# Rebalancing work between the engines in the pipelined conv-attention kernel: row-gate scaling, row sums, ScalarE and Pool trip order, and DMA row order

A Trainium2 kernel in raw Bass, reviewed for correctness before it was run.

## The reference

~~~python
import numpy as np
import jax
import jax.numpy as jnp
def _softmax(x, axis=-1):
    return jax.nn.softmax(x, axis=axis)
def _gelu(x):
    return jax.nn.gelu(x, approximate=True)
def _silu(x):
    return jax.nn.silu(x)
def _sigmoid(x):
    return jax.nn.sigmoid(x)
def _layernorm(x, axis=-1, eps=1e-5):
    m = jnp.mean(x, axis=axis, keepdims=True)
    v = jnp.var(x, axis=axis, keepdims=True)
    return (x - m) / jnp.sqrt(v + eps)
def _scatter_add(tgt, idx, src, axis=0):
    return tgt.at[idx].add(src)
def _segment_sum(src, seg, n):
    return jax.ops.segment_sum(src, seg, n)
kernel_name = 'mk_conv_preact_d1_conv_nchw512_a931c7'
def setup_inputs(seed: int = 0):
    np.random.seed(seed)
    _w = jnp.asarray
    def _rec_inputs():
        import jax
        import jax.numpy as jnp
        _gk = jax.random.key(seed)
        x = -7.109e-05 + 0.9999 * jax.random.normal(jax.random.fold_in(_gk, 1), (8, 512, 128, 128), jnp.float32)
        return x
    x = _rec_inputs()
    def _L0_conv_setup():
        import jax, jax.numpy as jnp
        import numpy as np
        GROUPS = 32
        C = 512
        CG = C // GROUPS
        B, H, W = (8, 128, 128)
        EPS = 1e-05
        def _gn(x, w, b):
            m = jnp.mean(x, axis=(2, 3), keepdims=True)
            v = jnp.mean((x - m) ** 2, axis=(2, 3), keepdims=True)
            xn = (x - m) * jax.lax.rsqrt(v + EPS)
            return xn * w[None, :, None, None] + b[None, :, None, None]
        def _conv1x1(x, w, b):
            return jnp.einsum('nchw,oc->nohw', x, w) + b[None, :, None, None]
        key = jax.random.key(seed)
        ks = jax.random.split(key, 12)
        s = lambda k, shape: jax.random.normal(k, shape, dtype=jnp.float32) * 0.05
        return {'x': jax.random.normal(ks[0], (B, C, H, W), dtype=jnp.float32), 'w_cc': s(ks[1], (CG, 2 * CG)), 'b_cc': s(ks[2], (CG,)), 'gn1_w': jnp.ones((CG,), jnp.float32), 'gn1_b': jnp.zeros((CG,), jnp.float32), 'w_s1': s(ks[3], (CG, CG)), 'b_s1': s(ks[4], (CG,)), 'w_ph': s(ks[5], (CG, CG)), 'b_ph': s(ks[6], (CG,)), 'w_pw': s(ks[7], (CG, CG)), 'b_pw': s(ks[8], (CG,)), 'w_s3': s(ks[9], (CG, CG, 3, 3)), 'b_s3': s(ks[10], (CG,)), 'gn2_w': jnp.ones((CG,), jnp.float32), 'gn2_b': jnp.zeros((CG,), jnp.float32)}
    _L0_conv_all = _L0_conv_setup()
    _L0_conv_in = {k: v for k, v in _L0_conv_all.items() if k in ('w_cc', 'b_cc', 'gn1_w', 'gn1_b', 'w_s1', 'b_s1', 'w_ph', 'b_ph', 'w_pw', 'b_pw', 'w_s3', 'b_s3', 'gn2_w', 'gn2_b', )}
    del _L0_conv_all
    return {
        "x": x,
        "L0_conv_w_cc": _L0_conv_in["w_cc"],
        "L0_conv_b_cc": _L0_conv_in["b_cc"],
        "L0_conv_gn1_w": _L0_conv_in["gn1_w"],
        "L0_conv_gn1_b": _L0_conv_in["gn1_b"],
        "L0_conv_w_s1": _L0_conv_in["w_s1"],
        "L0_conv_b_s1": _L0_conv_in["b_s1"],
        "L0_conv_w_ph": _L0_conv_in["w_ph"],
        "L0_conv_b_ph": _L0_conv_in["b_ph"],
        "L0_conv_w_pw": _L0_conv_in["w_pw"],
        "L0_conv_b_pw": _L0_conv_in["b_pw"],
        "L0_conv_w_s3": _L0_conv_in["w_s3"],
        "L0_conv_b_s3": _L0_conv_in["b_s3"],
        "L0_conv_gn2_w": _L0_conv_in["gn2_w"],
        "L0_conv_gn2_b": _L0_conv_in["gn2_b"],
    }
def reference(x, L0_conv_w_cc, L0_conv_b_cc, L0_conv_gn1_w, L0_conv_gn1_b, L0_conv_w_s1, L0_conv_b_s1, L0_conv_w_ph, L0_conv_b_ph, L0_conv_w_pw, L0_conv_b_pw, L0_conv_w_s3, L0_conv_b_s3, L0_conv_gn2_w, L0_conv_gn2_b):
    import jax
    import jax.numpy as jnp
    def _L0_conv_ref(x, w_cc, b_cc, gn1_w, gn1_b, w_s1, b_s1, w_ph, b_ph, w_pw, b_pw, w_s3, b_s3, gn2_w, gn2_b):
        import jax, jax.numpy as jnp
        import numpy as np
        GROUPS = 32
        C = 512
        CG = C // GROUPS
        B, H, W = (8, 128, 128)
        EPS = 1e-05
        def _gn(x, w, b):
            m = jnp.mean(x, axis=(2, 3), keepdims=True)
            v = jnp.mean((x - m) ** 2, axis=(2, 3), keepdims=True)
            xn = (x - m) * jax.lax.rsqrt(v + EPS)
            return xn * w[None, :, None, None] + b[None, :, None, None]
        def _conv1x1(x, w, b):
            return jnp.einsum('nchw,oc->nohw', x, w) + b[None, :, None, None]
        b, c, h, w = x.shape
        gx = x.reshape(b * GROUPS, c // GROUPS, h, w)
        gap = jnp.mean(gx, axis=(2, 3), keepdims=True)
        gmp = jnp.max(gx, axis=(2, 3), keepdims=True)
        ch = _conv1x1(jnp.concatenate([gap, gmp], axis=1), w_cc, b_cc)
        channel_weight = jax.nn.sigmoid(_gn(ch, gn1_w, gn1_b))
        x_h = jnp.mean(gx, axis=3, keepdims=True)
        x_w = jnp.mean(gx, axis=2, keepdims=True).transpose(0, 1, 3, 2)
        hw = _conv1x1(jnp.concatenate([x_h, x_w], axis=2), w_s1, b_s1)
        xh, xw = (hw[:, :, :h], hw[:, :, h:])
        pos_h = jax.nn.sigmoid(_conv1x1(xh, w_ph, b_ph))
        pos_w = jax.nn.sigmoid(_conv1x1(xw.transpose(0, 1, 3, 2), w_pw, b_pw))
        sx = gx * pos_h * pos_w
        sx = jax.lax.conv_general_dilated(sx, w_s3, (1, 1), 'SAME', dimension_numbers=('NCHW', 'OIHW', 'NCHW')) + b_s3[None, :, None, None]
        spatial_weight = jax.nn.sigmoid(_gn(sx, gn2_w, gn2_b))
        out = gx * (channel_weight * spatial_weight)
        return out.reshape(b, c, h, w)
    def _gn(v, G=32, eps=1e-5):
        B_, C_, H_, W_ = v.shape
        g = v.reshape(B_, G, C_ // G, H_, W_)
        m = jnp.mean(g, axis=(2, 3, 4), keepdims=True)
        s = jnp.var(g, axis=(2, 3, 4), keepdims=True)
        return ((g - m) / jnp.sqrt(s + eps)).reshape(v.shape)
    def _ln_c(v, eps=1e-6):
        m = jnp.mean(v, axis=1, keepdims=True)
        s = jnp.var(v, axis=1, keepdims=True)
        return (v - m) / jnp.sqrt(s + eps)
    def _ln_t(v, eps=1e-5):
        m = jnp.mean(v, axis=-1, keepdims=True)
        s = jnp.var(v, axis=-1, keepdims=True)
        return (v - m) / jnp.sqrt(s + eps)
    def _to_tokens(v):
        B_, C_, H_, W_ = v.shape
        return v.reshape(B_, C_, H_ * W_).transpose(0, 2, 1)
    def _from_tokens(t, like):
        B_, C_, H_, W_ = like.shape
        return t.transpose(0, 2, 1).reshape(B_, C_, H_, W_)
    x = x + _L0_conv_ref(_gn(x), L0_conv_w_cc, L0_conv_b_cc, L0_conv_gn1_w, L0_conv_gn1_b, L0_conv_w_s1, L0_conv_b_s1, L0_conv_w_ph, L0_conv_b_ph, L0_conv_w_pw, L0_conv_b_pw, L0_conv_w_s3, L0_conv_b_s3, L0_conv_gn2_w, L0_conv_gn2_b)
    return x
_drawn_inputs = setup_inputs
def setup_inputs(seed=0):
    import zlib
    import numpy as np
    out = dict(_drawn_inputs(seed))
    spreads = {'L0_conv_gn1_w': (1.0, 0.2),
     'L0_conv_gn1_b': (0.0, 0.8),
     'L0_conv_gn2_w': (1.0, 0.6),
     'L0_conv_gn2_b': (0.0, 0.8)}
    factors = {'L0_conv_w_s1': 22.983,
     'L0_conv_b_s1': 8.0,
     'L0_conv_w_ph': 8.0,
     'L0_conv_b_ph': 8.0,
     'L0_conv_w_pw': 8.0,
     'L0_conv_b_pw': 8.0,
     'L0_conv_b_s3': 64.0}
    for name, (base, spread) in spreads.items():
        noise = np.random.default_rng([zlib.crc32(name.encode()), seed]).standard_normal(out[name].shape)
        drawn = base * np.exp(spread * noise) if base else spread * noise
        out[name] = jnp.asarray(drawn.astype(out[name].dtype))
    for name, factor in factors.items():
        out[name] = (out[name] * factor).astype(out[name].dtype)
    return out
~~~

## The kernel before

This version passed the check below.

~~~python
from contextlib import ExitStack
import concourse.bass as bass
from concourse import mybir
F32 = mybir.dt.float32
BF16 = mybir.dt.bfloat16
ALU = mybir.AluOpType
ACT = mybir.ActivationFunctionType
AX_X = mybir.AxisListType.X
P = 128
N, C, HT, W = 8, 512, 128, 128
CG = 16
RB = P // CG
NB = HT // RB
GROUPS = N * C // CG
PIX = HT * W
WP = W + 2
UNITS = GROUPS // 2
XS = 6
EPS = 1e-5
KW = 3
BB = 4
BANKS = NB // BB
PAIRS = RB // 2
QUAD = 2 * CG
ROW_TILE = P // 2
W_LOADS = 3
PER = XS
LATE = BANKS + 1 + 2 * RB
def conv_attention(nc, x, by_channel, same_channel, row_masks, out):
    x_g = x.rearrange("n (g c) (b r) w -> (n g) r c b w", c=CG, r=RB)
    out_g = out.rearrange("n (g c) (b r) w -> (n g) r c b w", c=CG, r=RB)
    with ExitStack() as ctx:
        def sb(name, shape, dt=F32):
            return ctx.enter_context(nc.sbuf_tensor(name, shape, dt))
        def psum(name, shape):
            return ctx.enter_context(nc.psum_tensor(name, shape, F32))
        def sem(name):
            return ctx.enter_context(nc.semaphore(name))
        xt = sb("xt", [P, XS, 2, NB, W])
        gated = sb("gated", [P, 2, 2, NB + 2, WP])
        sp_buf = sb("sp_buf", [P, 4, NB, W])
        junk = sb("junk", [P, 3, NB * W], BF16)
        weights = sb("weights", [P, by_channel.shape[1]])
        masks = sb("masks", [P, 3, RB])
        mask_pix = sb("mask_pix", [P, RB])
        W_conv = sb("W_conv", [P, KW, P])
        w_part = sb("w_part", [P, 2, KW, P])
        W_s1h = sb("W_s1h", [P, P])
        W_s1w = sb("W_s1w", [P, P])
        W_rows = sb("W_rows", [P, P])
        W_cols = sb("W_cols", [P, P])
        b_pos = sb("b_pos", [P, 2])
        W_ph = sb("W_ph", [P, P])
        W_pw = sb("W_pw", [P, P])
        W_gap = sb("W_gap", [P, P])
        W_gmp = sb("W_gmp", [P, P])
        W_gap_m = sb("W_gap_m", [P, P])
        W_ch_m = sb("W_ch_m", [P, P])
        M_all = sb("M_all", [P, P])
        M_chan = sb("M_chan", [P, P])
        S_chan = sb("S_chan", [P, P])
        sums = sb("sums", [P, 2, 2, NB])
        fold8 = sb("fold8", [P, 2, 8, W])
        fold4 = sb("fold4", [P, 2, 4, W])
        W_rows_m = sb("W_rows_m", [P, P])
        W_cols_m = sb("W_cols_m", [P, P])
        mx = sb("mx", [P, 2, 2])
        all_in = sb("all_in", [P, XS, 4])
        late_in = sb("late_in", [P, 2, LATE])
        early_in = sb("early_in", [P, 2, 1 + BANKS])
        gmx = sb("gmx", [P, 2, 2])
        negm = sb("negm", [P, XS, 2])
        var_e = sb("var_e", [P, 2, 4])
        rstd = sb("rstd", [P, XS, 4])
        gate_h = sb("gate_h", [P, 2, 2, NB])
        gate_hr = sb("gate_hr", [P, 2, 2, NB])
        gate_w = sb("gate_w", [P, 2, 2, W])
        ch = sb("ch", [P, 4, 2])
        cgate = sb("cgate", [P, 2, 2])
        kfac = sb("kfac", [P, XS, 2])
        consts = sb("consts", [P, 8])
        share2 = sb("share2", [P, 4, BANKS])
        negm2 = sb("negm2", [P, 4])
        var2_e = sb("var2_e", [P, 4])
        rstd2 = sb("rstd2", [P, 4])
        scale2 = sb("scale2", [P, 4])
        bias2 = sb("bias2", [P, 4])
        conv_ps = psum("conv_ps", [P, BANKS, BB, W])
        norm_ps = psum("norm_ps", [P, 512])
        pos_ps = psum("pos_ps", [P, 512])
        gn2_ps = psum("gn2_ps", [P, 512])
        cw_ps = psum("cw_ps", [P, 512])
        w_in = sem("w_in")
        w_dve = sem("w_dve")
        w_pe = sem("w_pe")
        w_pool = sem("w_pool")
        x_in = [[sem(f"x_in{s}{j}") for j in range(2)] for s in range(XS)]
        stored = [sem(f"stored{s}") for s in range(4)]
        sums_done = sem("sums_done")
        tot_done = sem("tot_done")
        mx_done = sem("mx_done")
        mxx_done = sem("mxx_done")
        all_mm = sem("all_mm")
        negm_done = sem("negm_done")
        sq_done = sem("sq_done")
        var_done = sem("var_done")
        rstd_done = sem("rstd_done")
        fold8_done = sem("fold8_done")
        fold4_done = sem("fold4_done")
        pos_mm = sem("pos_mm")
        gates_done = sem("gates_done")
        ghr_done = sem("ghr_done")
        gp_done = sem("gp_done")
        mod_done = sem("mod_done")
        conv_mm = sem("conv_mm")
        evac = sem("evac")
        bank_free = sem("bank_free")
        upper_mm = sem("upper_mm")
        upper_ready = sem("upper_ready")
        late_mm = sem("late_mm")
        early_mm = sem("early_mm")
        negm2_done = sem("negm2_done")
        sq2_done = sem("sq2_done")
        var2_done = sem("var2_done")
        rstd2_done = sem("rstd2_done")
        aff2 = sem("aff2")
        sig2 = sem("sig2")
        fin_a = sem("fin_a")
        final = sem("final")
        gmx_done = sem("gmx_done")
        ch_mm = sem("ch_mm")
        ch_var = sem("ch_var")
        ch_norm = sem("ch_norm")
        cgate_done = sem("cgate_done")
        kfac_done = sem("kfac_done")
        def row_partitions(r):
            at = QUAD * (r // 2) + r % 2
            return slice(at, QUAD * (r // 2 + 1), 2)
        def later(n, first):
            return not isinstance(n, int) or n >= first
        def real(u):
            return not isinstance(u, int) or 0 <= u < UNITS
        def turns(eng, body):
            first, last = 1, (UNITS - 4) // PER
            for t in range(1 - XS, first * PER):
                body(t, t % PER, t // PER)
            with eng.Fori(first, last) as turn:
                for q in range(PER):
                    body(turn * PER + q, q, turn)
            for t in range(last * PER, UNITS + 1):
                body(t, t % PER, t // PER)
        def loads(k, q, d):
            return 16 * RB * (k + (q + d) // XS + 1)
        ends = [0]
        for k in (2 * CG, KW * 3 * CG, CG, CG, CG, len(_VECS)):
            ends.append(ends[-1] + k)
        wcc_rep, wconv_rep, ws1_rep, wph_rep, wpw_rep, vec = [
            weights[:, i:e] for i, e in zip(ends[:-1], ends[1:])]
        wcc_rep = wcc_rep.rearrange("p (s o) -> p s o", s=2)
        wconv_rep = wconv_rep.rearrange("p (kw kh o) -> p kw kh o", kw=KW, kh=3)
        V = {n: vec[:, i:i + 1] for i, n in enumerate(_VECS)}
        LATE_MEAN2 = slice(0, BANKS)
        LATE_VAR2 = slice(BANKS, BANKS + 1)
        MAXIMA = slice(BANKS + 1, LATE)
        EARLY_VAR2 = slice(2, 3)
        EARLY_MEAN2 = slice(3, 3 + BANKS)
        def after_late(t):
            return t + 4
        block = ctx.enter_context(nc.Block())
        @block.sync
        def _(sp):
            sp.dma_start(weights[:, :], by_channel).then_inc(w_in, 16)
            sp.dma_start(S_chan[:, :], same_channel).then_inc(w_in, 16)
            sp.dma_start(masks[:], row_masks).then_inc(w_in, 16)
            def body(t, q, k):
                def group(rows, n):
                    size = CG * PIX
                    at = n * size if isinstance(n, int) else sp.snap(n * size)
                    first = rows[0, 0]
                    return [bass.AP(tensor=first.tensor, offset=at + r * W, ap=[list(d) for d in first.ap])
                            for r in range(RB)]
                def load(v, vs, j):
                    if real(v):
                        come = group(x_g, 2 * v + j)
                        if later(v, XS):
                            sp.wait_ge(final, 2 * (v - XS) + j + 1)
                        for r in range(RB):
                            sp.dma_start(xt[row_partitions(r), vs, j], come[r]).then_inc(x_in[vs][j], 16)
                def store(u, s, j):
                    if real(u):
                        g = 2 * (s % 2) + j
                        to = group(out_g, 2 * u + j)
                        sp.wait_ge(final, 2 * u + j + 1)
                        for r in range(RB):
                            sp.dma_start(to[r], sp_buf[row_partitions(r), g]).then_inc(stored[g], 16)
                store(t - 1, (q - 1) % XS, 0)
                store(t - 1, (q - 1) % XS, 1)
                load(t + XS - 1, (q + XS - 1) % XS, 0)
                load(t + XS - 1, (q + XS - 1) % XS, 1)
            turns(sp, body)
            for g in range(4):
                sp.wait_ge(stored[g], 16 * RB * (GROUPS // 4))
        @block.gpsimd
        def _(pool):
            nc.gpsimd.memset(M_all[:, :], 1.0 / (CG * PIX)).then_inc(w_pool, 1)
            nc.gpsimd.memset(consts[:, 0:4], -0.5).then_inc(w_pool, 1)
            nc.gpsimd.memset(consts[:, 4:8], EPS).then_inc(w_pool, 1)
            nc.gpsimd.memset(var_e[:], 1.0).then_inc(w_pool, 1)
            nc.gpsimd.memset(all_in[:], 0.0).then_inc(w_pool, 1)
            nc.gpsimd.memset(late_in[:], 0.0).then_inc(w_pool, 1)
            pool.wait_ge(w_pool, 6)
            pool.wait_ge(w_in, 16 * W_LOADS)
            def rstd2_power(u, s, j):
                g = 2 * (s % 2) + j
                n = 2 * u + j
                pool.wait_ge(var2_done, n + 1)
                if later(n, 4):
                    pool.wait_ge(aff2, 2 * (n - 3))
                nc.gpsimd.tensor_tensor(rstd2[:, g:g + 1], var2_e[:, g:g + 1], consts[:, 0:1],
                                        ALU.pow).then_inc(rstd2_done, 1)
            def gate_products(u, s, j):
                d = s % 2
                if j == 0:
                    pool.wait_ge(ghr_done, u + 1)
                    pool.wait_ge(gates_done, 4 * u + 4)
                if later(u, 2):
                    pool.wait_ge(conv_mm, 8 * (u - 2) + 4 * (j + 1))
                nc.gpsimd.tensor_tensor(gated[:, d, j, 1:1 + NB, 1:1 + W],
                                        gate_w[:, d, j].unsqueeze(1).to_broadcast([P, NB, W]),
                                        gate_hr[:, d, j].unsqueeze(2).to_broadcast([P, NB, W]),
                                        ALU.mult).then_inc(gp_done, 1)
            def rstd_power(u, s):
                if real(u):
                    pool.wait_ge(var_done, u + 1)
                if real(u - 1):
                    pool.wait_ge(ch_var, 6 * (u - 1) + 6)
                if later(u, XS):
                    pool.wait_ge(final, 2 * (u - XS) + 2)
                first = 0 if real(u) else 2
                nc.gpsimd.tensor_tensor(rstd[:, s, first:4], var_e[:, s % 2, first:4], consts[:, first:4],
                                        ALU.pow).then_inc(rstd_done, 1)
            def end_factor(u, s):
                pool.wait_ge(cgate_done, u + 1)
                if later(u, XS):
                    pool.wait_ge(final, 2 * (u - XS) + 2)
                nc.gpsimd.tensor_tensor(kfac[:, s], cgate[:, s % 2], rstd[:, s, 0:2], ALU.mult).then_inc(kfac_done, 1)
            def body(t, q, k):
                a, sa = t + 1, (q + 1) % XS
                b, sb_ = t - 1, (q - 1) % XS
                c, sc = t + 2, (q + 2) % XS
                if real(a):
                    gate_products(a, sa, 0)
                    gate_products(a, sa, 1)
                if real(b):
                    rstd2_power(b, sb_, 0)
                if real(t):
                    end_factor(t, q)
                if real(b):
                    rstd2_power(b, sb_, 1)
                if real(c) or real(a):
                    rstd_power(c, sc)
            turns(pool, body)
        @block.scalar
        def _(act):
            act.wait_ge(w_in, 16 * W_LOADS)
            act.wait_ge(w_pool, 6)
            def evacuate(u, s, n):
                j, k = n // BANKS, n % BANKS
                g = 2 * (s % 2) + j
                act.wait_ge(conv_mm, 8 * u + n + 1)
                if k == 0:
                    if later(u, 2):
                        act.wait_ge(stored[g], 8 * RB * (u - s % 2))
                sums2 = late_in[:, s % 2, k:k + 1] if j == 0 else early_in[:, s % 2, 1 + k:2 + k]
                nc.scalar.activation(sp_buf[:, g, k * BB:(k + 1) * BB], conv_ps[:, k], ACT.Identity,
                                     bias=V["b_s3"], accum_out=sums2).then_inc(evac, 1)
            def square2(u, s, j):
                g = 2 * (s % 2) + j
                n = 2 * u + j
                if j == 0:
                    act.wait_ge(late_mm, after_late(u))
                    sums2 = gn2_ps[:, LATE_MEAN2]
                else:
                    act.wait_ge(early_mm, u + 1)
                    sums2 = cw_ps[:, EARLY_MEAN2]
                if later(n, 4):
                    act.wait_ge(sig2, n - 3)
                nc.scalar.activation(share2[:, g], sums2, ACT.Copy, scale=-1.0,
                                     accum_out=negm2[:, g:g + 1]).then_inc(negm2_done, 1)
                act.wait_ge(negm2_done, n + 1)
                act.wait_ge(evac, BANKS * (n + 1))
                if later(n, 1):
                    act.wait_ge(sq2_done, n)
                squares = early_in[:, s % 2, 0:1] if j == 0 else late_in[:, (s + 1) % 2, BANKS:BANKS + 1]
                nc.scalar.activation(junk[:, 2], sp_buf[:, g].rearrange("p b w -> p (b w)"), ACT.Square,
                                     bias=negm2[:, g:g + 1], accum_out=squares).then_inc(sq2_done, 1)
            def variance2(u, s, j):
                g = 2 * (s % 2) + j
                n = 2 * u + j
                if j == 0:
                    act.wait_ge(early_mm, u + 1)
                    squares2 = cw_ps[:, EARLY_VAR2]
                else:
                    act.wait_ge(late_mm, after_late(u + 1))
                    squares2 = gn2_ps[:, LATE_VAR2]
                if later(n, 4):
                    act.wait_ge(rstd2_done, n - 3)
                nc.scalar.activation(var2_e[:, g:g + 1], squares2, ACT.Identity,
                                     bias=consts[:, 4:5]).then_inc(var2_done, 1)
            def spatial_gate(u, s, j):
                g = 2 * (s % 2) + j
                n = 2 * u + j
                act.wait_ge(rstd2_done, n + 1)
                if later(n, 4):
                    act.wait_ge(sig2, n - 3)
                nc.scalar.activation(scale2[:, g:g + 1], rstd2[:, g:g + 1], ACT.Copy,
                                     scale=V["gn2_w"]).then_inc(aff2, 1)
                act.wait_ge(aff2, 2 * n + 1)
                nc.scalar.activation(bias2[:, g:g + 1], negm2[:, g:g + 1], ACT.Identity,
                                     scale=scale2[:, g:g + 1], bias=V["gn2_b"]).then_inc(aff2, 1)
                act.wait_ge(aff2, 2 * n + 2)
                act.wait_ge(sq2_done, n + 1)
                flat = sp_buf[:, g].rearrange("p b w -> p (b w)")
                nc.scalar.activation(flat, flat, ACT.Sigmoid, scale=scale2[:, g:g + 1],
                                     bias=bias2[:, g:g + 1]).then_inc(sig2, 1)
            def square1(u, s, j, come):
                if j == 0:
                    act.wait_ge(negm_done, u + 1)
                act.wait_ge(x_in[s][j], come)
                if later(u, 1):
                    act.wait_ge(sq_done, 2 * u + j - 1)
                nc.scalar.activation(junk[:, j], xt[:, s, j].rearrange("p b w -> p (b w)"), ACT.Square,
                                     bias=negm[:, s, j:j + 1], accum_out=all_in[:, (s + 1) % XS, j:j + 1]).then_inc(sq_done, 1)
            def gates(u, s):
                d = s % 2
                pos = pos_ps[:, 0:2 * (NB + W)].rearrange("p (j n) -> p j n", j=2)
                act.wait_ge(pos_mm, u + 1)
                act.wait_ge(rstd_done, u + 1)
                for j in range(2):
                    nc.scalar.activation(gate_h[:, d, j], pos[:, j, 0:NB], ACT.Sigmoid,
                                         scale=rstd[:, s, j:j + 1], bias=b_pos[:, 0:1]).then_inc(gates_done, 1)
                if later(u, 2):
                    act.wait_ge(gp_done, 2 * (u - 1))
                for j in range(2):
                    nc.scalar.activation(gate_w[:, d, j], pos[:, j, NB:NB + W], ACT.Sigmoid,
                                         scale=rstd[:, s, j:j + 1], bias=b_pos[:, 1:2]).then_inc(gates_done, 1)
            def channel_variance(u, s):
                act.wait_ge(ch_mm, u + 1)
                if later(u, 1):
                    act.wait_ge(cgate_done, u)
                for j in range(2):
                    nc.scalar.activation(ch[:, 0, j:j + 1], cw_ps[:, j:j + 1], ACT.Identity,
                                         scale=rstd[:, s, j:j + 1], bias=V["b_cc"]).then_inc(ch_var, 1)
                for j in range(2):
                    act.wait_ge(ch_var, 6 * u + j + 1)
                    nc.scalar.activation(ch[:, 1, j:j + 1], ch[:, 0, j:j + 1], ACT.Identity, scale=-1.0,
                                         bias=ch[:, 0, j:j + 1]).then_inc(ch_var, 1)
                act.wait_ge(ch_var, 6 * u + 4)
                nc.scalar.activation(ch[:, 2], ch[:, 1], ACT.Square).then_inc(ch_var, 1)
                act.wait_ge(ch_var, 6 * u + 5)
                if later(u, 1):
                    act.wait_ge(rstd_done, u)
                nc.scalar.activation(var_e[:, (s + 1) % 2, 2:4], ch[:, 2], ACT.Identity,
                                     bias=consts[:, 4:5]).then_inc(ch_var, 1)
            def channel_gate(u, s):
                act.wait_ge(rstd_done, u + 2)
                for j in range(2):
                    nc.scalar.activation(ch[:, 3, j:j + 1], ch[:, 1, j:j + 1], ACT.Copy,
                                         scale=rstd[:, (s + 1) % XS, 2 + j:3 + j]).then_inc(ch_norm, 1)
                act.wait_ge(ch_norm, 2 * u + 2)
                if later(u, 2):
                    act.wait_ge(kfac_done, u - 1)
                nc.scalar.activation(cgate[:, s % 2], ch[:, 3], ACT.Sigmoid, scale=V["gn1_w"],
                                     bias=V["gn1_b"]).then_inc(cgate_done, 1)
            def body(t, q, k):
                a, sa = t + 1, (q + 1) % XS
                b, sb_ = t - 1, (q - 1) % XS
                c, sc = t + 2, (q + 2) % XS
                if real(b):
                    evacuate(b, sb_, 7)
                if real(a):
                    gates(a, sa)
                if real(t):
                    channel_gate(t, q)
                if real(c):
                    square1(c, sc, 0, loads(k, q, 2))
                if real(t):
                    evacuate(t, q, 0)
                if real(c):
                    square1(c, sc, 1, loads(k, q, 2))
                if real(t):
                    evacuate(t, q, 1)
                if real(b):
                    variance2(b, sb_, 0)
                    square2(b, sb_, 1)
                if real(t):
                    evacuate(t, q, 2)
                if real(b):
                    spatial_gate(b, sb_, 0)
                if real(t):
                    evacuate(t, q, 3)
                    evacuate(t, q, 4)
                if real(a):
                    channel_variance(a, sa)
                if real(t):
                    evacuate(t, q, 5)
                if real(b):
                    variance2(b, sb_, 1)
                if real(t):
                    square2(t, q, 0)
                if real(b):
                    spatial_gate(b, sb_, 1)
                if real(t):
                    evacuate(t, q, 6)
            turns(act, body)
        @block.vector
        def _(dve):
            made = [0]
            def link(ins):
                made[0] += 1
                ins.then_inc(w_dve, 1)
                dve.wait_ge(w_dve, made[0])
            dve.wait_ge(w_in, 16 * W_LOADS)
            def expand(dst, rep, mask):
                by_row = mask.rearrange("p (q t) -> p q t", t=2)
                for pair in range(PAIRS):
                    link(nc.vector.tensor_tensor(
                        dst[:, QUAD * pair:QUAD * (pair + 1)].rearrange("p (o t) -> p o t", t=2),
                        rep.unsqueeze(2).to_broadcast([P, CG, 2]),
                        by_row[:, pair].unsqueeze(1).to_broadcast([P, CG, 2]), ALU.mult))
            for kw in range(KW):
                expand(W_conv[:, kw], wconv_rep[:, kw, 1], masks[:, 1])
                for i, kh in enumerate((0, 2)):
                    expand(w_part[:, i, kw], wconv_rep[:, kw, kh], masks[:, kh])
                    link(nc.vector.tensor_tensor(W_conv[:, kw], W_conv[:, kw], w_part[:, i, kw], ALU.add))
            expand(W_s1h[:, :], ws1_rep[:, :], masks[:, 1])
            expand(W_ph[:, :], wph_rep[:, :], masks[:, 1])
            expand(W_pw[:, :], wpw_rep[:, :], masks[:, 1])
            expand(W_gmp[:, :], wcc_rep[:, 1], masks[:, 1])
            for dst, rep in ((W_s1w, ws1_rep[:, :]), (W_gap, wcc_rep[:, 0])):
                for pair in range(PAIRS):
                    link(nc.vector.tensor_scalar(
                        dst[:, QUAD * pair:QUAD * (pair + 1)].rearrange("p (o t) -> p o t", t=2),
                        rep.unsqueeze(2).to_broadcast([P, CG, 2]), 1.0 / RB, None, ALU.mult))
            link(nc.vector.tensor_tensor(W_ch_m[:, :], W_gap[:, :], W_gmp[:, :], ALU.add))
            link(nc.vector.tensor_scalar(W_gap_m[:, :], W_gap[:, :], 1.0 / (NB * W), None, ALU.mult))
            link(nc.vector.tensor_scalar(M_chan[:, :], S_chan[:, :], 1.0 / PIX, None, ALU.mult))
            link(nc.vector.tensor_scalar(mask_pix[:, :], masks[:, 1], float(PIX), None, ALU.mult))
            dve.wait_ge(w_pe, 1)
            link(nc.vector.tensor_copy(W_rows_m[:, :], pos_ps[:, 0:P]))
            link(nc.vector.tensor_copy(W_cols_m[:, :], pos_ps[:, P:2 * P]))
            link(nc.vector.tensor_scalar(W_rows[:, :], pos_ps[:, 0:P], 1.0 / W, None, ALU.mult))
            link(nc.vector.tensor_scalar(W_cols[:, :], pos_ps[:, P:2 * P], 1.0 / NB, None, ALU.mult))
            link(nc.vector.tensor_tensor(W_gap_m[:, :], W_gap_m[:, :], norm_ps[:, 0:P], ALU.subtract))
            link(nc.vector.tensor_tensor(b_pos[:, :], pos_ps[:, 2 * P:2 * P + 2], vec[:, 4:6], ALU.add))
            link(nc.vector.memset(gated[:].rearrange("p s j b w -> p (s j b w)"), 0.0))
            def gate_x(u, s, j):
                g = 2 * (s % 2) + j
                n = 2 * u + j
                flat = sp_buf[:, g].rearrange("p b w -> p (b w)")
                dve.wait_ge(sig2, n + 1)
                nc.vector.scalar_tensor_tensor(flat, xt[:, s, j].rearrange("p b w -> p (b w)"), negm[:, s, j:j + 1],
                                               flat, ALU.add, ALU.mult).then_inc(fin_a, 1)
            def add_x(u, s, j):
                g = 2 * (s % 2) + j
                n = 2 * u + j
                flat = sp_buf[:, g].rearrange("p b w -> p (b w)")
                dve.wait_ge(fin_a, n + 1)
                dve.wait_ge(kfac_done, u + 1)
                nc.vector.scalar_tensor_tensor(flat, flat, kfac[:, s, j:j + 1],
                                               xt[:, s, j].rearrange("p b w -> p (b w)"),
                                               ALU.mult, ALU.add).then_inc(final, 1)
            def fold_columns(u, s):
                if later(u, 1):
                    dve.wait_ge(fold4_done, u)
                nc.vector.tensor_tensor(fold8[:], xt[:, s, :, 0:8], xt[:, s, :, 8:16], ALU.add).then_inc(fold8_done, 1)
                dve.wait_ge(fold8_done, u + 1)
                if later(u, 1):
                    dve.wait_ge(pos_mm, u)
                nc.vector.tensor_tensor(fold4[:], fold8[:, :, 0:4], fold8[:, :, 4:8], ALU.add).then_inc(fold4_done, 1)
            def row_sums(u, s, j, come):
                dve.wait_ge(x_in[s][j], come)
                if later(u, 2):
                    dve.wait_ge(pos_mm, u - 1)
                nc.vector.tensor_reduce(sums[:, s % 2, j], xt[:, s, j], AX_X, ALU.add).then_inc(sums_done, 1)
            def totals(u, s):
                dve.wait_ge(sums_done, 2 * u + 2)
                if later(u, XS):
                    dve.wait_ge(ch_mm, u - XS + 1)
                nc.vector.tensor_reduce(all_in[:, s, 2:4], sums[:, s % 2], AX_X, ALU.add).then_inc(tot_done, 1)
            def maxima(u, s):
                if later(u, 1):
                    dve.wait_ge(mxx_done, u)
                nc.vector.tensor_reduce(mx[:, s % 2], xt[:, s].rearrange("p j b w -> p j (b w)"), AX_X,
                                        ALU.max).then_inc(mx_done, 1)
                dve.wait_ge(mx_done, u + 1)
                if later(u, 2):
                    dve.wait_ge(late_mm, after_late(u - 5))
                nc.vector.tensor_tensor(late_in[:, (s + 1) % 2, MAXIMA].rearrange("p (j r) -> p j r", j=2),
                                        mx[:, s % 2].unsqueeze(2).to_broadcast([P, 2, RB]),
                                        mask_pix[:, :].unsqueeze(1).to_broadcast([P, 2, RB]),
                                        ALU.mult).then_inc(mxx_done, 1)
            def channel_maxima(u, s):
                dve.wait_ge(late_mm, after_late(u - 3))
                if real(u - 4):
                    dve.wait_ge(var2_done, 2 * (u - 4) + 2)
                if real(u - 3):
                    dve.wait_ge(negm2_done, 2 * (u - 3) + 1)
                if later(u, 2):
                    dve.wait_ge(ch_mm, u - 1)
                nc.vector.tensor_reduce(gmx[:, s % 2], gn2_ps[:, MAXIMA].rearrange("p (j r) -> p j r", j=2),
                                        AX_X, ALU.max).then_inc(gmx_done, 1)
            def variance1(u, s):
                dve.wait_ge(all_mm, u + 2)
                if later(u, 2):
                    dve.wait_ge(rstd_done, u - 1)
                nc.vector.tensor_scalar(var_e[:, s % 2, 0:2], norm_ps[:, 0:2], EPS, None, ALU.add).then_inc(var_done, 1)
            def mean1(u, s):
                dve.wait_ge(all_mm, u + 1)
                if later(u, XS):
                    dve.wait_ge(final, 2 * (u - XS) + 2)
                nc.vector.tensor_scalar(negm[:, s], norm_ps[:, 2:4], -1.0, None, ALU.mult).then_inc(negm_done, 1)
            def scaled_row_gate(u, s):
                dve.wait_ge(gates_done, 4 * u + 4)
                dve.wait_ge(rstd_done, u + 1)
                if later(u, 2):
                    dve.wait_ge(gp_done, 2 * (u - 1))
                nc.vector.tensor_tensor(gate_hr[:, s % 2], gate_h[:, s % 2],
                                        rstd[:, s, 0:2].unsqueeze(2).to_broadcast([P, 2, NB]),
                                        ALU.mult).then_inc(ghr_done, 1)
            def modulate(u, s, j):
                dve.wait_ge(gp_done, 2 * u + j + 1)
                inner = gated[:, s % 2, j, 1:1 + NB, 1:1 + W]
                nc.vector.scalar_tensor_tensor(inner, xt[:, s, j], negm[:, s, j:j + 1], inner,
                                               ALU.add, ALU.mult).then_inc(mod_done, 1)
            def body(t, q, k):
                a, sa = t + 1, (q + 1) % XS
                b, sb_ = t - 1, (q - 1) % XS
                c, sc = t + 2, (q + 2) % XS
                e, se = t + 3, (q + 3) % XS
                if real(e):
                    row_sums(e, se, 0, loads(k, q, 3))
                if real(a):
                    scaled_row_gate(a, sa)
                if real(e):
                    row_sums(e, se, 1, loads(k, q, 3))
                    totals(e, se)
                if real(c):
                    channel_maxima(c, sc)
                if real(e):
                    maxima(e, se)
                if real(a):
                    modulate(a, sa, 0)
                    modulate(a, sa, 1)
                if real(b):
                    gate_x(b, sb_, 0)
                    add_x(b, sb_, 0)
                if real(c):
                    variance1(c, sc)
                if real(e):
                    mean1(e, se)
                    fold_columns(e, se)
                if real(b):
                    gate_x(b, sb_, 1)
                    add_x(b, sb_, 1)
            turns(dve, body)
        @block.tensor
        def _(pe):
            pe.wait_ge(w_dve, 70)
            pe.wait_ge(w_pool, 6)
            nc.tensor.matmul(norm_ps[:, 0:P], M_all[:, :], W_ch_m[:, :], start=True, stop=True)
            nc.tensor.matmul(pos_ps[:, 0:P], W_s1h[:, :], W_ph[:, :], start=True, stop=True)
            nc.tensor.matmul(pos_ps[:, P:2 * P], W_s1w[:, :], W_pw[:, :], start=True, stop=True)
            nc.tensor.matmul(pos_ps[:, 2 * P:2 * P + 1], W_ph[:, :], V["b_s1"], start=True, stop=True)
            nc.tensor.matmul(pos_ps[:, 2 * P + 1:2 * P + 2], W_pw[:, :], V["b_s1"], start=True,
                             stop=True).then_inc(w_pe, 1)
            pe.wait_ge(w_dve, 77)
            pos = pos_ps[:, 0:2 * (NB + W)].rearrange("p (j n) -> p j n", j=2)
            def mm(ps, lhsT, rhs, start=True, stop=True):
                return nc.tensor.matmul(ps, lhsT, rhs, start=start, stop=stop)
            def body(t, q, k):
                a, sa = t + 1, (q + 1) % XS
                b, sb_ = t - 1, (q - 1) % XS
                c, sc = t + 2, (q + 2) % XS
                dc = sc % 2
                e, se = t + 3, (q + 3) % XS
                def all_channels():
                    if real(c) or real(e):
                        if real(e):
                            pe.wait_ge(tot_done, e + 1)
                        if real(c):
                            pe.wait_ge(sq_done, 2 * c + 2)
                            pe.wait_ge(negm_done, c + 1)
                            if later(c, 1):
                                pe.wait_ge(var_done, c)
                        mm(norm_ps[:, 0:4], M_all[:, :], all_in[:, se]).then_inc(all_mm, 1)
                def late():
                    if real(t):
                        pe.wait_ge(evac, 8 * t + BANKS)
                    if real(b):
                        pe.wait_ge(sq2_done, 2 * b + 2)
                        pe.wait_ge(negm2_done, 2 * b + 2)
                    if real(b - 1):
                        pe.wait_ge(var2_done, 2 * b)
                    if real(e):
                        pe.wait_ge(mxx_done, e + 1)
                    if real(c):
                        pe.wait_ge(gmx_done, c + 1)
                    if real(t) or real(b) or real(e):
                        mm(gn2_ps[:, 0:LATE], M_chan[:, :], late_in[:, q % 2]).then_inc(late_mm, 1)
                def early():
                    if real(b):
                        pe.wait_ge(sq2_done, 2 * b + 1)
                        pe.wait_ge(evac, 8 * b + 8)
                        if later(b, 1):
                            pe.wait_ge(var2_done, 2 * b - 1)
                            pe.wait_ge(negm2_done, 2 * b)
                        mm(cw_ps[:, 2:3 + BANKS], M_chan[:, :], early_in[:, sb_ % 2]).then_inc(early_mm, 1)
                def positions():
                    if real(c):
                        pe.wait_ge(sums_done, 2 * c + 2)
                        pe.wait_ge(fold4_done, c + 1)
                        pe.wait_ge(negm_done, c + 1)
                        if later(c, 1):
                            pe.wait_ge(gates_done, 4 * c)
                        shift = negm[:, sc].unsqueeze(2)
                        mm(pos[:, :, 0:NB], W_rows[:, :], sums[:, dc], stop=False)
                        mm(pos[:, :, 0:NB], W_rows_m[:, :], shift.to_broadcast([P, 2, NB]), start=False)
                        for i in range(4):
                            mm(pos[:, :, NB:NB + W], W_cols[:, :], fold4[:, :, i], start=i == 0, stop=False)
                        mm(pos[:, :, NB:NB + W], W_cols_m[:, :], shift.to_broadcast([P, 2, W]),
                           start=False).then_inc(pos_mm, 1)
                def channel():
                    if real(a):
                        pe.wait_ge(gmx_done, a + 1)
                        pe.wait_ge(tot_done, a + 1)
                        if later(a, 1):
                            pe.wait_ge(ch_var, 6 * (a - 1) + 2)
                        if real(b - 1):
                            pe.wait_ge(negm2_done, 2 * b)
                        mm(cw_ps[:, 0:2], W_gap_m[:, :], all_in[:, sa, 2:4], stop=False)
                        mm(cw_ps[:, 0:2], W_gmp[:, :], gmx[:, sa % 2], start=False).then_inc(ch_mm, 1)
                def tiles(u, d, n, half, kw, start):
                    j, k = n // BANKS, n % BANKS
                    for o in range(PAIRS):
                        band = 1 + BB * k
                        if half == 1 and o == 0:
                            band -= 1
                        if half == 0 and o == PAIRS - 1:
                            band += 1
                        rows = slice(ROW_TILE * half, ROW_TILE * (half + 1))
                        cols = slice(QUAD * o, QUAD * (o + 1))
                        ins = mm(conv_ps[cols, k], W_conv[rows, kw, cols],
                                 gated[rows, d, j, band:band + BB, kw:kw + W], start=start and kw == 0,
                                 stop=not start and kw == KW - 1)
                    return ins
                def slot(n, first=0, last=KW):
                    if real(t) and first == 0:
                        if n % BANKS == 0:
                            pe.wait_ge(mod_done, 2 * t + n // BANKS + 1)
                        if later(8 * t + n, BANKS):
                            pe.wait_ge(evac, 8 * t + n - BANKS + 1)
                        pe.sem_inc(bank_free, 1)
                    for kw in range(first, last):
                        if real(t):
                            ins = tiles(t, q % 2, n, 0, kw, True)
                            if kw == KW - 1:
                                ins.then_inc(upper_mm, 1)
                        if real(t) if n > 0 else real(b):
                            if kw == 0:
                                pe.wait_ge(upper_mm, 8 * t + n)
                                pe.sem_inc(upper_ready, 1)
                            if n > 0:
                                ins = tiles(t, q % 2, n - 1, 1, kw, False)
                            else:
                                ins = tiles(b, sb_ % 2, 7, 1, kw, False)
                            if kw == KW - 1:
                                ins.then_inc(conv_mm, 1)
                slot(0)
                slot(1)
                slot(2)
                channel()
                early()
                for n in range(3, 7):
                    slot(n)
                late()
                all_channels()
                positions()
                slot(7)
            turns(pe, body)
_VECS = ["b_cc", "gn1_w", "gn1_b", "b_s1", "b_ph", "b_pw", "b_s3", "gn2_w", "gn2_b"]
def kernel(**inputs):
    import numpy as np
    import concourse.bacc as bacc
    from concourse.bass_utils import run_bass_kernel_spmd
    def get(name):
        return np.asarray(inputs["L0_conv_" + name])
    p = np.arange(P)
    c, r = p % QUAD // 2, 2 * (p // QUAD) + p % 2
    o = np.arange(RB)
    same_channel = (c[:, None] == c[None, :]).astype(np.float32)
    row_masks = np.stack([o[None, :] == (r[:, None] + 1 - kh) % RB for kh in range(3)], 1).astype(np.float32)
    wconv = get("w_s3").transpose(1, 3, 2, 0).reshape(CG, KW * 3 * CG)
    arrays = {
        "x": np.asarray(inputs["x"]),
        "by_channel": np.concatenate([get("w_cc").reshape(CG, 2, CG).transpose(2, 1, 0).reshape(CG, 2 * CG),
                                      wconv, get("w_s1"), get("w_ph").T, get("w_pw").T,
                                      np.stack([get(n) for n in _VECS], 1)], 1)[c],
        "same_channel": same_channel,
        "row_masks": row_masks.reshape(P, 3 * RB),
    }
    arrays = {f"in_{n}": np.ascontiguousarray(a) for n, a in arrays.items()}
    nc = bacc.Bacc("TRN2", target_bir_lowering=False, num_devices=1)
    t = {n[3:]: nc.dram_tensor(n, a.shape, mybir.dt.from_np(a.dtype), kind="ExternalInput").ap()
         for n, a in arrays.items()}
    out = nc.dram_tensor("out_0", (N, C, HT, W), F32, kind="ExternalOutput").ap()
    conv_attention(nc, t["x"], t["by_channel"], t["same_channel"], t["row_masks"], out)
    res = run_bass_kernel_spmd(nc, [arrays], core_ids=[0])
    return res.results[0]["out_0"]
~~~

## The change

The change takes load off the vector engine and shortens the chain from the position gates to the gated input. The scaled row gate moves to GpSimd, directly ahead of the products that consume it, and both groups' row sums become one reduction with one increment per unit. ScalarE computes the gates before the last evacuation of the previous unit, and GpSimd forms the final factor between the two gate products. Loads and stores alternate between the lower and upper partition halves.

~~~diff
--- before.py
+++ after.py
@@ -135,8 +135,9 @@
         kfac_done = sem("kfac_done")
         def row_partitions(r):
             at = QUAD * (r // 2) + r % 2
             return slice(at, QUAD * (r // 2 + 1), 2)
+        ROW_ORDER = [r + half for r in range(RB // 2) for half in (0, RB // 2)]
         def later(n, first):
             return not isinstance(n, int) or n >= first
         def real(u):
             return not isinstance(u, int) or 0 <= u < UNITS
@@ -183,16 +184,16 @@
                     if real(v):
                         come = group(x_g, 2 * v + j)
                         if later(v, XS):
                             sp.wait_ge(final, 2 * (v - XS) + j + 1)
-                        for r in range(RB):
+                        for r in ROW_ORDER:
                             sp.dma_start(xt[row_partitions(r), vs, j], come[r]).then_inc(x_in[vs][j], 16)
                 def store(u, s, j):
                     if real(u):
                         g = 2 * (s % 2) + j
                         to = group(out_g, 2 * u + j)
                         sp.wait_ge(final, 2 * u + j + 1)
-                        for r in range(RB):
+                        for r in ROW_ORDER:
                             sp.dma_start(to[r], sp_buf[row_partitions(r), g]).then_inc(stored[g], 16)
                 store(t - 1, (q - 1) % XS, 0)
                 store(t - 1, (q - 1) % XS, 1)
                 load(t + XS - 1, (q + XS - 1) % XS, 0)
@@ -217,13 +218,19 @@
                 if later(n, 4):
                     pool.wait_ge(aff2, 2 * (n - 3))
                 nc.gpsimd.tensor_tensor(rstd2[:, g:g + 1], var2_e[:, g:g + 1], consts[:, 0:1],
                                         ALU.pow).then_inc(rstd2_done, 1)
+            def scaled_row_gate(u, s):
+                pool.wait_ge(gates_done, 4 * u + 4)
+                if later(u, 2):
+                    pool.wait_ge(gp_done, 2 * (u - 1))
+                nc.gpsimd.tensor_tensor(gate_hr[:, s % 2], gate_h[:, s % 2],
+                                        rstd[:, s, 0:2].unsqueeze(2).to_broadcast([P, 2, NB]),
+                                        ALU.mult).then_inc(ghr_done, 1)
             def gate_products(u, s, j):
                 d = s % 2
                 if j == 0:
                     pool.wait_ge(ghr_done, u + 1)
-                    pool.wait_ge(gates_done, 4 * u + 4)
                 if later(u, 2):
                     pool.wait_ge(conv_mm, 8 * (u - 2) + 4 * (j + 1))
                 nc.gpsimd.tensor_tensor(gated[:, d, j, 1:1 + NB, 1:1 + W],
                                         gate_w[:, d, j].unsqueeze(1).to_broadcast([P, NB, W]),
@@ -248,14 +255,16 @@
                 a, sa = t + 1, (q + 1) % XS
                 b, sb_ = t - 1, (q - 1) % XS
                 c, sc = t + 2, (q + 2) % XS
                 if real(a):
+                    scaled_row_gate(a, sa)
                     gate_products(a, sa, 0)
+                if real(t):
+                    end_factor(t, q)
+                if real(a):
                     gate_products(a, sa, 1)
                 if real(b):
                     rstd2_power(b, sb_, 0)
-                if real(t):
-                    end_factor(t, q)
                 if real(b):
                     rstd2_power(b, sb_, 1)
                 if real(c) or real(a):
                     rstd_power(c, sc)
@@ -375,12 +384,12 @@
             def body(t, q, k):
                 a, sa = t + 1, (q + 1) % XS
                 b, sb_ = t - 1, (q - 1) % XS
                 c, sc = t + 2, (q + 2) % XS
-                if real(b):
-                    evacuate(b, sb_, 7)
                 if real(a):
                     gates(a, sa)
+                if real(b):
+                    evacuate(b, sb_, 7)
                 if real(t):
                     channel_gate(t, q)
                 if real(c):
                     square1(c, sc, 0, loads(k, q, 2))
@@ -477,15 +486,18 @@
                 dve.wait_ge(fold8_done, u + 1)
                 if later(u, 1):
                     dve.wait_ge(pos_mm, u)
                 nc.vector.tensor_tensor(fold4[:], fold8[:, :, 0:4], fold8[:, :, 4:8], ALU.add).then_inc(fold4_done, 1)
-            def row_sums(u, s, j, come):
-                dve.wait_ge(x_in[s][j], come)
+            def row_sums(u, s, come):
+                for j in range(2):
+                    dve.wait_ge(x_in[s][j], come)
                 if later(u, 2):
                     dve.wait_ge(pos_mm, u - 1)
-                nc.vector.tensor_reduce(sums[:, s % 2, j], xt[:, s, j], AX_X, ALU.add).then_inc(sums_done, 1)
+                nc.vector.tensor_reduce(sums[:, s % 2].rearrange("p j b -> p (j b)"),
+                                        xt[:, s].rearrange("p j b w -> p (j b) w"), AX_X,
+                                        ALU.add).then_inc(sums_done, 1)
             def totals(u, s):
-                dve.wait_ge(sums_done, 2 * u + 2)
+                dve.wait_ge(sums_done, u + 1)
                 if later(u, XS):
                     dve.wait_ge(ch_mm, u - XS + 1)
                 nc.vector.tensor_reduce(all_in[:, s, 2:4], sums[:, s % 2], AX_X, ALU.add).then_inc(tot_done, 1)
             def maxima(u, s):
@@ -519,16 +531,8 @@
                 dve.wait_ge(all_mm, u + 1)
                 if later(u, XS):
                     dve.wait_ge(final, 2 * (u - XS) + 2)
                 nc.vector.tensor_scalar(negm[:, s], norm_ps[:, 2:4], -1.0, None, ALU.mult).then_inc(negm_done, 1)
-            def scaled_row_gate(u, s):
-                dve.wait_ge(gates_done, 4 * u + 4)
-                dve.wait_ge(rstd_done, u + 1)
-                if later(u, 2):
-                    dve.wait_ge(gp_done, 2 * (u - 1))
-                nc.vector.tensor_tensor(gate_hr[:, s % 2], gate_h[:, s % 2],
-                                        rstd[:, s, 0:2].unsqueeze(2).to_broadcast([P, 2, NB]),
-                                        ALU.mult).then_inc(ghr_done, 1)
             def modulate(u, s, j):
                 dve.wait_ge(gp_done, 2 * u + j + 1)
                 inner = gated[:, s % 2, j, 1:1 + NB, 1:1 + W]
                 nc.vector.scalar_tensor_tensor(inner, xt[:, s, j], negm[:, s, j:j + 1], inner,
@@ -538,13 +542,9 @@
                 b, sb_ = t - 1, (q - 1) % XS
                 c, sc = t + 2, (q + 2) % XS
                 e, se = t + 3, (q + 3) % XS
                 if real(e):
-                    row_sums(e, se, 0, loads(k, q, 3))
-                if real(a):
-                    scaled_row_gate(a, sa)
-                if real(e):
-                    row_sums(e, se, 1, loads(k, q, 3))
+                    row_sums(e, se, loads(k, q, 3))
                     totals(e, se)
                 if real(c):
                     channel_maxima(c, sc)
                 if real(e):
@@ -617,9 +617,9 @@
                             pe.wait_ge(negm2_done, 2 * b)
                         mm(cw_ps[:, 2:3 + BANKS], M_chan[:, :], early_in[:, sb_ % 2]).then_inc(early_mm, 1)
                 def positions():
                     if real(c):
-                        pe.wait_ge(sums_done, 2 * c + 2)
+                        pe.wait_ge(sums_done, c + 1)
                         pe.wait_ge(fold4_done, c + 1)
                         pe.wait_ge(negm_done, c + 1)
                         if later(c, 1):
                             pe.wait_ge(gates_done, 4 * c)
~~~

## The check

The check is the build for the chip, then a run in the instruction-level simulator with its race detector on. The run must end, and the outputs must be finite and agree with the reference within bounds. The ways it can end:

A. it passes
B. a data race: two accesses to the same memory (SBUF, PSUM or DRAM) that nothing orders, a PSUM bank conflict among them
C. a semaphore race: a wait that different increments can meet, or an increment or clear that is not ordered with a wait and can change what the wait sees
D. deadlock or hang: instructions wait on each other for ever, whether the build finds the cycle, the simulator stops, or the run times out
E. NaN or inf turns up in an output or on the way
F. wrong values: finite, but they differ from the reference by more than the check allows
G. a read of memory that was never written or still holds another tile's data, or an access out of bounds
H. the build refuses the kernel: no space, an operand or instruction that the hardware rules do not allow, or a check of the builder such as low-precision accumulation
I. the chip stops the program with an error

## The review, before the run

**Scaled row gate on GpSimd (highest risk).** Four buffers are involved.
- `gate_h`, read after write: `pool.wait_ge(gates_done, 4 * u + 4)` covers all four activations of unit u. The wait dropped from `gate_products` is implied, because this one comes earlier in the same stream. It therefore covers `gate_w` too.
- `rstd[:, s, 0:2]`: the old explicit `rstd_done` wait is gone. GpSimd's `rstd_power(u)` increments `rstd_done`, ScalarE's `gates(u)` waits for `u + 1`, and its `gates_done` returns to GpSimd. The order is transitive, as it already is for `end_factor`, which reads `rstd` after waiting only on `cgate_done`.
- `gate_hr`, read after write: `pool.wait_ge(ghr_done, u + 1)` stays in `gate_products` for j == 0, so the engine waits for its own write. For reuse, `gp_done >= 2 * (u - 1)` means both products of u-2 are finished.
- `gate_h`, write after read: `gates(u)` has no direct wait on the reader of u-2. That reader completes before the `ghr_done >= u - 1` wait in GpSimd's trip u-3. `rstd_power(u)` is issued in trip u-2, and ScalarE waits for its `rstd_done` in trip u-1. This chain has the least slack, but it closes.

**What DVE lost.** It no longer waits on `gates_done` or `rstd_done` for the row gate.
- `variance1` has its own `rstd_done` wait for `var_e`.
- `modulate` waits on `gp_done`, and GpSimd had already waited on `conv_mm` before that product.
- `add_x` waits on `kfac_done`. `channel_maxima` keeps `late_mm`, `var2_done` and `negm2_done` for the PSUM bank it shares with ScalarE.

**Row sums.** `sums_done` now rises once per unit. Its only waits are in `totals` (`u + 1`) and `positions` (`c + 1`), and both were changed. Both `x_in[s][j]` are waited to full count before the one reduction. The views `p (j b) w` and `p (j b)` merge adjacent contiguous axes, giving [128, 32, 128] into [128, 32]. `pos_mm >= u - 1` still protects `sums` against `positions(u-2)`. The `totals(u-2)` read is covered because `all_channels` waits on `tot_done` before that `positions`.

**ScalarE order.** `gates(a)` in trip t needs `pos_mm` t+2 and `rstd_done` t+2, both from trip t-1. On TensorE, `positions` in trip t-1 precedes `slot(7)` and needs only `evac >= 8(t-1)+4`, not unit t-1's eighth evacuation. Evacuation (b,7) is first required by `early()` and by `slot(3)` (`evac >= 8t`) in trip t, by which time `gates(a)` can finish. Evacuations keep their order among themselves, so the `evac` counts hold.

**GpSimd order.** `end_factor(t)` now stands before `gate_products(a, 1)`. It needs `channel_gate(t)`, which follows evacuation (b,7), which needs `conv_mm` 8b+8 from `slot(0)` of trip t. That slot needs `evac >= 8t-3` and `mod_done >= 2t+1`, both from trip t-1. DVE's `modulate(a, 1)` therefore waits longer but in no cycle. `rstd2_power(b, 0)` still runs after work that ScalarE finishes before `spatial_gate(b, 0)`.

**Start and end.** `scaled_row_gate(0)` runs at t = -1, when `rstd_power(0)` and `positions(0)` ran at t = -2. At t = 127, `channel_gate(127)` wants `rstd_done` 129, and increments for c = 0..128 supply it. The Fori covers t = 6..119, where every guarded wait is valid.

**DMA order.** `ROW_ORDER` is [0, 4, 1, 5, 2, 6, 3, 7], a permutation of eight rows. Loads and stores still add 128 per group, and every wait is for a full count. Reuse of `xt` still hangs on `final`, after the combined reduction.

**Operands and numerics.** The moved multiply is fp32, SBUF only and three-dimensional, like the existing products, with one zero-step input. The arithmetic is unchanged and no allocation grew.

Least trust: the indirect ordering of `gate_h` and `rstd` through `rstd_done` and `gates_done`.

A 93%, B 2.5%, C 0.5%, D 2%, E 0.3%, F 0.7%, G 0.3%, H 0.6%, I 0.1%.

Forecast: A.

## The result

The version passed the check. It also gave the right result on a Trainium2 chip.

## An earlier try

An earlier version of this change deadlocked:

~~~text
DeadlockException: Deadlock detected!
simulate(): machine quiescent with 16 timeline(s) still parked — deadlock:
  core 0 I-152: parked on SemWait { wait: SyncWait { sync_type: semaphore, id: 150, ant_name: Some("final"), wait_mode: sem_ge_imm, wait_value: Some(1), wait_reg: None }, receive_overhead_ns: 0 }
  core 0 I-1637: parked on SemWait { wait: SyncWait { sync_type: semaphore, id: 127, ant_name: Some("var_done"), wait_mode: sem_ge_imm, wait_value: Some(1), wait_reg: None }, receive_overhead_ns: 35 }
  core 0 I-1639: parked on DeviceAcquire { device: Engine { engine: Pool, component: WAIT_STAGE }, role: OTHER, parts: DeviceParts { mask: 65535, mode: 0 } }
  core 0 I-1641: parked on DeviceAcquire { device: Engine { engine: Pool, component: WAIT_STAGE }, role: OTHER, parts: DeviceParts { mask: 65535, mode: 0 } }
  core 0 I-1642: parked on DeviceAcquire { device: Engine { engine: Pool, component: WAIT_STAGE }, role: OTHER, parts: DeviceParts { mask: 65535, mode: 0 } }
  core 0 I-1644: parked on DeviceAcquire { device: Engine { engine: Pool, component: WAIT_STAGE }, role: OTHER, parts: DeviceParts { mask: 65535, mode: 0 } }
[cut]
~~~

From that version to this one:

~~~diff
--- before.py
+++ after.py
@@ -544,6 +544,7 @@
                 e, se = t + 3, (q + 3) % XS
                 if real(e):
                     row_sums(e, se, loads(k, q, 3))
+                    totals(e, se)
                 if real(c):
                     channel_maxima(c, sc)
                 if real(e):
~~~

## Why

**One call decides whether the pipeline starts.** The earlier try differs from this version by a single line, `totals(e, se)` after `row_sums(e, se, loads(k, q, 3))`. Without that call nothing increments `tot_done`.

Unit 0 is `e` in trip t = -3. There TensorE's `late()` passes, because DVE's `maxima(0)` stands before anything that blocks for good. TensorE then meets `pe.wait_ge(tot_done, e + 1)` in `all_channels`, ahead of the matmul that raises `all_mm`. In the same trip DVE reaches `mean1(0)`, which waits for `all_mm >= 1`.

`variance1(0)` stands one trip further on, so `var_done` stays at 0. GpSimd's first wait in its trips is `rstd_power(0)` in trip -2, and the printed `var_done` wait of 1 matches it. The printed `final` wait of 1 matches `store(0)` in trip 1 on the sync engine. The Pool lines at WAIT_STAGE fit instructions queued behind the first. The parked TensorE and DVE lines are not printed, so that middle part is read from the code. It is not a ring of waits but an increment that nobody makes.

**The halved count.** `row_sums` now increments `sums_done` once per unit, and both waits follow: `dve.wait_ge(sums_done, u + 1)` and `pe.wait_ge(sums_done, c + 1)`. Had `totals` kept `2 * u + 2`, unit 0 would wait for 2 with one increment made. The next increment, `row_sums(1)`, stands behind that wait on the same engine (not run).

**Row gate on GpSimd.** `pool.wait_ge(gates_done, 4 * u + 4)` covers `gate_h` and also `gate_w`, which the later products read. The dropped `rstd_done` wait is replaced by a chain: `rstd_power(u)` raises `rstd_done`, ScalarE's `gates(u)` waits for it, and `gates_done` comes back. `gate_hr` is guarded by `pool.wait_ge(ghr_done, u + 1)` before the products, and for reuse by `gp_done >= 2 * (u - 1)`.

`gate_h` is overwritten by `gates(u)` in ScalarE's trip u-1. Its reader, the row gate of u-2, runs in GpSimd's trip u-3 and is waited for through `ghr_done`. `rstd_power(u)` follows in trip u-2, and `gates(u)` waits for its increment. Without the wait on `ghr_done`, no other wait in the code orders the products after the write of `gate_hr` (not run).

**ScalarE and GpSimd order.** `gates(a)` needs `positions(a)` from TensorE's trip t-1. That sits before `slot(7)`, and no step up to it needs the eighth evacuation of unit t-1. `slot(0)` of trip t asks for `evac >= 8t - 3`, the fifth evacuation of unit t-1, made in ScalarE's trip t-1. So evacuation 7 may stand after `gates(a)`.

`end_factor(t)` now precedes `gate_products(a, 1)`. It needs `channel_gate(t)`, which follows evacuation (b, 7), which needs `slot(0)` of trip t. That slot needs `mod_done >= 2t + 1`, already raised in DVE's trip t-1. No link leads back to the held product.

**DMA order.** `ROW_ORDER` is a permutation of eight rows, and each group's waits ask for all of them, so issue order changes no count.

**What stays open.** The earlier try stops before the first row gate in trip -1, so it says nothing about the moved work. Only the passing check and the run on a chip cover that. No run took out one of the waits kept here by itself, so their necessity is argued from code. Any gain in speed is not shown.

## On a chip

The version also gave the right result on a Trainium2 chip, so the values are confirmed there for that run, but its timing covers only the engine overlaps that occurred. The Trainium skill's DMA page says that a partial DMA semaphore value does not tell which bytes have landed; in the code the waits on `x_in` and `stored` ask for all eight DMAs of a group. Nothing shown measures speed on the chip.

## The review in hindsight

The forecast of a pass was right. Three steps carried it: counting `sums_done` against both of its waits ("Its only waits are in `totals` (`u + 1`) and `positions` (`c + 1`), and both were changed"), following `rstd` and `gate_h` through `rstd_done` and `gates_done`, and showing that the `positions` that `gates(a)` waits for needs only "`evac >= 8(t-1)+4`, not unit t-1's eighth evacuation".

There is one real gap. The review checked the text of the wait in `totals`, and leaned on `tot_done` to cover the read of `sums`, but never said that the body still calls `totals`. The call sits in the very block of DVE's body that the change rewrote, and the earlier try deadlocked without it. The line `totals(e, se)` under `row_sums(e, se, loads(k, q, 3))` would have closed this.

The place named as deserving least trust, the indirect order of `gate_h` and `rstd`, was a sound choice for a race. The neighbouring failure that a run shows was a lost producer instead.

## What to carry to other kernels

When calls in an engine's body are merged or moved, list every semaphore whose increment lived in that block and find each producer's call site, not only its definition. One dropped call can starve waits far downstream, and the deadlock report may print engines far from the one that lost its producer. When two increments become one, work out every wait on that semaphore again from the new count, on all engines.
